# A change to a kernel

A Trainium2 kernel in raw Bass. Each change is traced through the code before it is run; then its result is given, and at the end why.

## The inputs

From the reference program:

~~~python
kernel_name = 'mk_gnn_resnorm_d4_gnn_r32_eda0b3'
~~~

The reference program's inputs, by name, type and shape:

~~~text
x: float32 [3125, 64]
src: int32 [100000]
dst: int32 [100000]
edge_attr_16: float32 [100000, 16]
edge_attr_64: float32 [100000, 64]
edge_attr_9: float32 [100000, 9]
edge_type_64: int32 [100000]
edge_weight1: float32 [100000, 1]
L0_gnn_W_l: float32 [64, 64]
L0_gnn_b_l: float32 [64]
L0_gnn_W_r: float32 [64, 64]
L0_gnn_b_r: float32 [64]
L0_gnn_W_e: float32 [16, 64]
L0_gnn_att: float32 [4, 16]
L0_gnn_bias: float32 [64]
L0_gnn_gamma: float32 [64]
L0_gnn_beta: float32 [64]
L1_gnn_Wq: float32 [64, 128]
L1_gnn_Cqk: float32 [64, 9, 128]
L1_gnn_Cv: float32 [64, 9, 128]
L1_gnn_k_w1: float32 [64, 64]
L1_gnn_k_b1: float32 [64]
L1_gnn_k_w2: float32 [64, 128]
L1_gnn_k_b2: float32 [128]
L1_gnn_v_w1: float32 [64, 64]
L1_gnn_v_b1: float32 [64]
L1_gnn_v_w2: float32 [64, 128]
L1_gnn_v_b2: float32 [128]
L1_gnn_W_out: float32 [128, 64]
L1_gnn_W_self: float32 [64, 64]
L1_gnn_gamma: float32 [64]
L1_gnn_beta: float32 [64]
L2_gnn_Wq: float32 [64, 64]
L2_gnn_bq: float32 [64]
L2_gnn_Wk: float32 [64, 64]
L2_gnn_bk: float32 [64]
L2_gnn_Wv: float32 [64, 64]
L2_gnn_bv: float32 [64]
L2_gnn_Wo: float32 [64, 64]
L2_gnn_bo: float32 [64]
L2_gnn_Wf: float32 [64, 64]
L2_gnn_bf: float32 [64]
L2_gnn_gamma: float32 [64]
L2_gnn_beta: float32 [64]
L3_gnn_basis: float32 [64, 64, 64]
L3_gnn_comp: float32 [64, 64]
L3_gnn_bias: float32 [64]
L3_gnn_res_w: float32 [64, 64]
L3_gnn_res_b: float32 [64]
L3_gnn_gamma: float32 [64]
L3_gnn_beta: float32 [64]
~~~

## The kernel

This version passes the check below. Parts that the changes do not touch are left out, as marked.

~~~python
import concourse.bass as bass
from concourse import mybir
from contextlib import ExitStack
F32 = mybir.dt.float32
I32 = mybir.dt.int32
BF16 = mybir.dt.bfloat16
F32R = mybir.dt.float32r
U16 = mybir.dt.uint16
ALU = mybir.AluOpType
ACT = mybir.ActivationFunctionType
AX = mybir.AxisListType
NODES, EDGES, D = 3125, 100000, 64
P = 128
K = 25
NP = NODES // K
NPAD = P * K
C = 8
J = 784
NCH = J // C
EPAD = P * J
RELS = 64
SH = 9
CH = 16
HEADS = [4, 8, 4, 4]
SUMS = [68, 136, 68, 64]
# ... lines 26 to 31 stand in the diff
    return 0 if t < PICK_FROM else (2, 1, 2, 1, 2)[(t - PICK_FROM) % 5]
PICKED = [(t, c) for t in range(NCH) for c in range(C - picks(t), C)]
PICK_AT = [sum(picks(q) for q in range(t)) for t in range(NCH)]
ROWS_AT = [sum(C - picks(q) for q in range(t % 4, t + 1, 4)) for t in range(NCH)]
assert len(PICKED) == 8 * BATCHES
BATCHES3 = 13
MASKS = RELS // 4
MASKED_CHUNKS = 88
LAST_MASK = [MASKED_CHUNKS * (i + 1) // BATCHES3 - 1 for i in range(BATCHES3)]
def masks_before(t):
    i = sum(last < t for last in LAST_MASK)
    if i == BATCHES3:
        return MASKS * BATCHES3
    begin = LAST_MASK[i - 1] + 1 if i else 0
    return MASKS * i + MASKS * (t - begin) // (LAST_MASK[i] + 1 - begin)
MASKS_AT = [masks_before(t) for t in range(NCH + 1)]
def columns_made():
    made, left = [0] * NCH, 0
    for t in range(NCH):
# ... lines 51 to 71 left out
def graph_kernel(nc, x, dst_shifted, src, ea16t, ea64t, ea9t, etype, ew, src8, type8, w64, we8, cfix, w1, w2, b1, b2, wout, vecs, basis,
# ... lines 73 to 83 left out
    relidx = dram("relidx", [P, J], I32)
# ... lines 85 to 89 left out
    def unique(name):
        uses[name] = uses.get(name, 0) + 1
        return name if uses[name] == 1 else f"{name}_{uses[name]}"
    top = ExitStack()
    with top:
        def sb(name, shape, dt=F32, ctx=top):
            return ctx.enter_context(nc.sbuf_tensor(unique(name), shape, dt))
# ... lines 97 to 108 left out
        END_AT = sb("END_AT", [P, K], I32)
        START_AT = sb("START_AT", [P, K], I32)
        FIRST_DST = sb("FIRST_DST", [P, 1], I32)
        CARRY_AT = sb("CARRY_AT", [P, 1], I32)
        PASS = sb("PASS", [P, 1])
        SC = [sb(f"SC{b}", [P, max(ROW), 1 + C]) for b in range(2)]
        SRC = sb("SRC", [P, J], I32)
        parked = top.enter_context(nc.semaphore("parked"))
# ... lines 117 to 121 left out
        def phase_semaphore(name):
            sem = nc.alloc_semaphore(unique(name))
# ... lines 124 to 131 left out
        class Steps:
            def __init__(self, eng, sem, base=0):
                self.eng, self.sem, self.base, self.n = eng, sem, base, 0
            def do(self, ins):
                ins.then_inc(self.sem, 1)
                self.n += 1
                return ins
            def wait(self, back=0):
                self.eng.wait_ge(self.sem, self.base + (self.n - back))
            def then(self, ins):
                self.do(ins)
# ... lines 143 to 154 left out
        def wait(eng, sem, value):
            if not isinstance(value, int) or value > 0:
                eng.wait_ge(sem, value)
                if eng is nc.sync and not isinstance(value, int):
                    eng.sem_inc(parked, 1)
# ... lines 160 to 166 left out
        spread_zeroed = top.enter_context(nc.semaphore("spread_zeroed"))
        carry_nulled = [top.enter_context(nc.semaphore(f"carry_nulled{l}")) for l in range(4)]
# ... lines 169 to 175 left out
        with ExitStack() as ctx:
            def s(name):
                return phase_semaphore(name)
            DSTX = sb("DSTX", [P, 2, J], I32, ctx)
            NEXT = sb("NEXT", [P, 2], I32, ctx)
            TYPES = sb("TYPES", [P, J], I32, ctx)
            RIDX = sb("RIDX", [P, J], I32, ctx)
            TH = sb("TH", [P, KT], I32, ctx)
# ... lines 184 to 186 left out
            AT_SEG = sb("AT_SEG", [P, KT], I32, ctx)
            GS = sb("GS", [P, KT, SEG], I32, ctx)
            ST = sb("ST", [P, 6, KT], F32, ctx)
            FB = ctx.enter_context(nc.psum_tensor(unique("FB"), [P, 512], F32))
            PR = [ctx.enter_context(nc.psum_tensor(unique(f"PR{b}"), [P, 512], F32)) for b in range(2)]
# ... lines 192 to 318 left out
        def project(weights, n_out, biases, tables, keep, spread_at=None, spread_tab=spread, width=64, relations=None, pieces=None):
            per = 512 // n_out
            units = [(k, min(per, K - k)) for k in range(0, K, per)]
            with ExitStack() as ctx:
# ... lines 323 to 330 left out
                PT = [ctx.enter_context(nc.psum_tensor(unique(f"PT{b}"), [P, 512], F32)) for b in range(2)]
                PO = [ctx.enter_context(nc.psum_tensor(unique(f"PO{b}"), [P, 512], F32)) for b in range(4)]
                if relations is not None:
                    whi_all, wlo_all = relations
                    BASIS = sb("BASIS", [64, P, 64], F32, ctx)
                    PW = [ctx.enter_context(nc.psum_tensor(unique(f"PW{b}"), [P, 512], F32)) for b in range(2)]
                    basis_in, rel_w, rel_hi, rel_lo = s("basis_in"), s("rel_w"), s("rel_hi"), s("rel_lo")
                if pieces is not None:
                    KV3, NODE_F = pieces
                    REST = sb("REST", [P, K, 128], F32, ctx)
                    NODE = sb("NODE", [P, K], I32, ctx)
# ... lines 342 to 346 left out
                with nc.Block() as block:
# ... lines 348 to 376 left out
                    def _(act):
                        for g, (k0, m) in enumerate(GROUPS):
                            act.wait_ge(t_done, g + 1)
                            nc.scalar.activation(XT[:, k0 * P:(k0 + m) * P], PT[g % 2][0:64, 0:m * P], ACT.Copy)\
                              .then_inc(t_copied, 1)
                        if pieces is not None:
                            act.wait_ge(m_copied, len(units))
                            nc.scalar.activation(KV3[:, :, 0, :], TAB[:, :, 0:128], ACT.Copy).then_inc(kv_high, 1)
                        if relations is not None:
                            for g in range(8):
                                if pieces is not None and g == 1:
                                    act.wait_ge(kv_rest, 1)
                                    nc.scalar.activation(KV3[:, :, 1, :], REST[:, :, :], ACT.Copy).then_inc(kv_middle, 1)
                                act.wait_ge(rel_w, g + 1)
                                nc.scalar.activation(whi_all[:, :, 8 * g:8 * g + 8],
                                                     PW[g % 2][:, :].rearrange("i (o r) -> i r o", o=8), ACT.Copy)\
                                  .then_inc(rel_hi, 1)
                    @block.vector
                    def _(v):
                        if doubles:
                            nc.vector.tensor_copy(XD[:, :, :], X[:, :, :].rearrange("p k f -> p (k f)").unsqueeze(2)
                                                  .to_broadcast([P, K * D, 2])).then_inc(doubled, 1)
                        for u, (k0, m) in enumerate(units):
                            v.wait_ge(m_done, u + 1)
                            nc.vector.tensor_tensor(
                                TAB[:, k0:k0 + m, :],
                                PO[u % 4][:, 0:m * n_out].rearrange("p (k n) -> p k n", k=m),
                                biases.unsqueeze(1).to_broadcast([P, m, n_out]), ALU.add).then_inc(m_copied, 1)
                        if keep is not None:
                            v.wait_ge(m_copied, len(units))
                            nc.vector.tensor_copy(KEEP[:, :, :], TAB[:, :, keep:keep + 64])\
# ... lines 408 to 414 stand in the diff
                              .then_inc(kv_rest, 1)
                        if relations is not None:
                            for g in range(8):
                                if pieces is not None and g == 2:
                                    v.wait_ge(kv_middle, 1)
                                    nc.vector.tensor_tensor(KV3[:, :, 2, :], REST[:, :, :], KV3[:, :, 1, :],
                                                            ALU.subtract).then_inc(kv_low, 1)
                                v.wait_ge(rel_hi, g + 1)
                                nc.vector.tensor_tensor(wlo_all[:, :, 8 * g:8 * g + 8],
                                                        PW[g % 2][:, :].rearrange("i (o r) -> i r o", o=8),
                                                        whi_all[:, :, 8 * g:8 * g + 8].bitcast(F32),
                                                        ALU.subtract).then_inc(rel_lo, 1)
                    @block.gpsimd
                    def _(pool):
                        if pieces is not None:
                            nc.gpsimd.iota(NODE[:, :], [[1, K]], base=0, channel_multiplier=K).then_inc(numbered, 1)
                        if spread_at is not None:
                            pool.wait_ge(spread_zeroed, 16 * BLANKS)
                            for k in range(K):
# ... lines 434 to 459 left out
        def project_relations(WHI, WLO, XG, xg_in):
            with ExitStack() as ctx:
# ... lines 462 to 467 left out
                PT = [ctx.enter_context(nc.psum_tensor(unique(f"PT{b}"), [P, 512], F32)) for b in range(2)]
                PO = [ctx.enter_context(nc.psum_tensor(unique(f"PO{b}"), [P, 512], F32)) for b in range(6)]
# ... lines 470 to 478 left out
                with nc.Block() as block:
# ... lines 480 to 533 left out
                    def _(act):
                        def high(g):
                            k0, m = GROUPS[g]
                            act.wait_ge(t_done, g + 1)
                            nc.scalar.activation(XT2[:, k0 * P:(k0 + m) * P], PT[g % 2][:, 0:m * P], ACT.Copy)\
                              .then_inc(t_high, 1)
                            nc.scalar.activation(XT[:, k0 * P:(k0 + m) * P], PT[g % 2][0:64, 0:m * P], ACT.Copy)\
# ... lines 541 to 543 left out
                        for u in range(0, K * 8, 2):
# ... lines 545 to 548 left out
                            nc.scalar.activation(YS[k % 3][:, g * 512:(g + 1) * 512], PO[u % 6][:, :], ACT.Copy)\
# ... lines 550 to 593 left out
        def row_view(tab, t):
            return tab.rearrange("(p j) f -> p j f", j=J)[:, bass.ds(t * C, C), :]
        def before(n, b):
            return n - (1 - b)
        class Edges:
            def __init__(self, ctx, layer, tables, indices, deep=2):
                self.layer, self.tables, self.indices, self.deep = layer, tables, indices, deep
                self.H, self.R = HEADS[layer], SUMS[layer]
                self.FE = self.H * CH
                self.weights = self.R > self.FE
                self.running_max = layer < 2
                self.ctx = ctx
                self.N_READY = (10, 8, 7, 7)[layer] + deep - 2
                H, R = self.H, self.R
                self.MS = [SC[b][:, R:R + H, :] for b in range(2)]
                self.IDX = {n: self.pair(f"IDX_{n}", [P, C], I32) for n in indices}
                self.G = [self.several(f"G{g}", [P, C, w]) for g, (_, w, _) in enumerate(tables)]
                if layer == 0:
# ... lines 612 to 617 stand in the diff
                    decays = ctx.enter_context(nc.psum_tensor(unique("DECAYS"), [P, 1024], F32))
                    self.DEC = [decays[:, 0:112 * (1 + C)].rearrange("p (r j) -> p r j", j=1 + C),
                                sb("DEC_REST", [P, R - 112, 1 + C], F32, ctx)]
                else:
                    self.DEC = self.pair("DEC", [P, R, 1 + C])
                self.OUT = self.several("OUT", [P, C, R + H])
                if layer == 0:
                    factors = self.bank("FACTORS")
                    self.EX = [factors[:, 2 * H * C * b:2 * H * C * (b + 1)]
                               .rearrange("p (a h j) -> p a h j", a=2, h=H) for b in range(2)]
                elif layer != 2:
                    self.EX = self.pair("EX", [P, 2, H, C])
                self.ARG = sb("ARG", [P, 2, H, C], F32, ctx)
                self.LG = sb("LG", [P, H, 1 + C], F32, ctx)
                self.BR = sb("BR", [P, H, 1 + C], F32, ctx)
                if layer != 1:
                    self.T1 = sb("T1", [P, C, self.FE], F32, ctx)
                self.idx_in = [self.sem(f"idx_in{b}") for b in range(2)]
                self.attr_in, self.stored = ([self.sem(f"{name}{d}") for d in range(deep)] for name in ("attr_in", "stored"))
                self.rows_in = [[self.sem(f"rows{g}_in{d}") for d in range(deep)] for g in range(len(tables))]
                self.ready, self.a_steps, self.b_steps = self.sem("ready"), self.sem("a_steps"), self.sem("b_steps")
                self.args_ready, self.exps_ready = self.sem("args_ready"), self.sem("exps_ready")
                self.decays_ready, self.scanned = self.sem("decays_ready"), self.sem("scanned")
                self.max_carried = self.sem("max_carried")
                if layer == 2:
                    self.sent = self.sem("sent")
                self.copied_out, self.weighted = self.sem("copied_out"), self.sem("weighted")
                if layer in (0, 2):
                    self.RAW = self.several("RAW", [P, C, 64])
                    if layer == 0:
# ... lines 648 to 657 stand in the diff
                    self.raw_turned, self.held, self.expanded = (self.sem("raw_turned"), self.sem("held"),
                                                                 self.sem("expanded"))
                    self.x_steps, self.first_in = self.sem("x_steps"), self.sem("first_in")
            def sem(self, name):
                return phase_semaphore(name)
            def pair(self, name, shape, dt=F32):
                return [sb(f"{name}{b}", shape, dt, self.ctx) for b in range(2)]
            def several(self, name, shape, dt=F32):
                return [sb(f"{name}{d}", shape, dt, self.ctx) for d in range(self.deep)]
            def place(self, t, n, b):
                return (b, n) if self.deep == 2 else (t % self.deep, t // self.deep)
            def wide(self, name, rows):
                two_banks = self.ctx.enter_context(nc.psum_tensor(unique(name), [P, 1024], F32))
                return two_banks[:, 0:rows * (1 + C)].rearrange("p (r j) -> p r j", j=1 + C)
            def bank(self, name):
                return self.ctx.enter_context(nc.psum_tensor(unique(name), [P, 512], F32))
            def constants(self, eng):
                fills = [(SC[1][:, 0:self.R, :], 0.0), (self.MS[1], NEG), (self.BR[:, :, :], NEG)]
                if self.running_max:
# ... lines 677 to 680 left out
                fills += [(self.OUT[d][:, :, self.R:], 0.0) for d in range(self.deep)]
# ... lines 682 to 693 left out
            def turn(self, act, t, n, b, first):
# ... lines 695 to 700 left out
                    else:
                        wait(act, self.expanded, t - 1)
                if self.layer == 0:
                    if first:
                        wait(act, self.first_in, 16)
                    carry = self.FIRST[:, :].unsqueeze(2) if first else self.XE[1 - b][:, :, C:C + 1]
                    nc.scalar.activation(self.XI[b][:, :, 0:1], carry, ACT.Copy)
                elif first:
                    wait(act, self.first_in, 16)
                    nc.scalar.activation(self.XI[b][:, :, 0:1], self.FIRST[:, :].unsqueeze(2), ACT.Copy)
                nc.scalar.activation(self.XI[b][:, :, 1:1 + C], self.RAW[d][:, :, :].rearrange("p j f -> p f j"),
                                     ACT.Copy).then_inc(self.raw_turned, 1)
                if self.layer == 2:
                    self.same_factors(act, t, b, first)
                else:
                    nc.scalar.activation(self.HOLD[b][:, :, 1:1 + C],
                                         SAME[:, bass.ds(t * C, C)].unsqueeze(1).to_broadcast([P, 64, C]),
                                         ACT.Copy).then_inc(self.held, 1)
            def expand(self, v, t, n, b, first):
# ... lines 720 to 725 stand in the diff
                nc.vector.tensor_tensor_scan(flat(self.XE[b][:, :, :]), flat(self.HOLD[b][:, 0:64, :]),
                                             flat(self.XI[b][:, :, :]), 0.0, ALU.mult, ALU.add)\
                    .then_inc(self.expanded, 1)
                wait(v, self.expanded, t + 1)
            def gathers(self, pool):
                def step(t, n, b, first, last):
                    wait(pool, self.idx_in[b], (n + 1) * (16 * len(self.indices)))
                    if not first:
                        if self.layer == 0:
                            wait(pool, self.weighted, t - 1)
                        else:
                            wait(pool, self.scanned, t - 1)
                    pool.sem_inc(parked, 1)
                    for c in range(C):
                        for g, (tab, _, which) in enumerate(self.tables):
                            pool.indirect_dma_start(
                                out=self.G[g][b][:, c, :], out_offset=None, in_=tab,
                                in_offset=bass.IndirectOffsetOnAxis(ap=self.IDX[which][b][:, c:c + 1], axis=0),
                            ).then_inc(self.rows_in[g][b], 16)
# ... lines 745 to 779 left out
            def sums(self, v, t, n, b, first, rows, weight=None):
                H, FE, R = self.H, self.FE, self.R
                st = Steps(v, self.b_steps, t * (1 if self.layer == 2 else 2))
                wait(v, self.decays_ready, (t + 1) * self.n_decays())
                if self.layer == 2:
                    wait(v, self.sent, t * 2 + 2)
                if weight is None:
                    w = self.EX[b][:, 1, :, :].unsqueeze(2).to_broadcast([P, H, CH, C])
                    ins = nc.vector.tensor_tensor(
                        self.MSG[:, 0:FE, 1:1 + C].rearrange("p (h c) j -> p h c j", c=CH),
                        rows.rearrange("p j (h c) -> p h c j", c=CH), w, ALU.mult)
                    if self.layer == 0:
                        ins.then_inc(self.weighted, 1)
                    else:
                        st.do(ins)
                    if self.layer == 0:
                        st.do(nc.vector.tensor_copy(self.MSG[:, FE:R, 1:1 + C], self.EX[b][:, 1, :, :]))
                else:
                    st.do(nc.vector.tensor_tensor(self.MSG[:, :, 1:1 + C], rows.rearrange("p j f -> p f j"),
                                                  weight.unsqueeze(1).to_broadcast([P, FE, C]), ALU.mult))
                if self.layer != 2:
                    st.do(nc.vector.tensor_copy(self.MSG[:, :, 0:1], SC[1 - b][:, 0:R, C:C + 1]))
# ... lines 802 to 805 left out
                nc.vector.tensor_tensor_scan(flat(SC[b][:, 0:R, :]), flat(self.DEC[b][:, :, :]),
                                             flat(self.MSG[:, :, :]), 0.0, ALU.mult, ALU.add)\
                    .then_inc(self.scanned, 1)
                wait(v, self.scanned, t + 1)
            def carry_maxima(self, act, t, b):
                nc.scalar.activation(self.LG[:, :, 0:1], self.MS[b][:, :, C:C + 1], ACT.Copy)\
# ... lines 812 to 814 left out
            def factors(self, act, t, n, b, first):
                H, FE, R = self.H, self.FE, self.R
                if self.layer == 2:
                    wait(act, self.scanned, t)
                    nc.scalar.activation(self.MSG[:, :, 0:1], SC[1 - b][:, 0:R, C:C + 1], ACT.Copy)\
                      .then_inc(self.sent, 1)
# ... lines 821 to 824 left out
                if self.running_max:
                    nc.scalar.activation(self.EX[b][:, :, :, :], self.ARG[:, :, :, :], ACT.Exp)\
# ... lines 827 to 830 left out
                    decay = self.EX[b][:, 0, :, :]
                    nc.scalar.activation(self.DEC[b][:, 0:FE, 1:1 + C].rearrange("p (h c) j -> p h c j", c=CH),
                                         decay.unsqueeze(2).to_broadcast([P, H, CH, C]), ACT.Copy)\
                      .then_inc(self.decays_ready, 1)
                    nc.scalar.activation(self.DEC[b][:, FE:R, 1:1 + C], decay, ACT.Copy)\
                      .then_inc(self.decays_ready, 1)
                    return
                if self.layer == 2:
                    nc.scalar.activation(self.XI[1 - b][:, :, 0:1], self.XE[b][:, :, C:C + 1], ACT.Copy)
                    nc.scalar.activation(self.EX[b][:, 1, :, :], self.ARG[:, 1, :, :], ACT.Exp, scale=1.0 / D ** 0.5)\
                      .then_inc(self.exps_ready, 1)
                    wait(act, self.exps_ready, t + 1)
                    nc.scalar.activation(self.MSG[:, FE:R, 1:1 + C], self.EX[b][:, 1, :, :], ACT.Copy)\
                      .then_inc(self.sent, 1)
                else:
                    self.same_factors(act, t, b, first)
            def same_factors(self, act, t, b, first):
# ... lines 848 to 850 left out
                nc.scalar.activation(self.DEC[b][:, :, 1:1 + C],
                                     SAME[:, bass.ds(t * C, C)].unsqueeze(1).to_broadcast([P, self.R, C]),
                                     ACT.Copy)\
                  .then_inc(self.decays_ready, 1)
            def store_rows(self, act, t, n, b, early):
                R, H = self.R, self.H
# ... lines 857 to 860 left out
                WD = R + H if self.running_max else R
                nc.scalar.activation(self.OUT[d][:, :, 0:WD], SC[b][:, 0:WD, 1:1 + C].rearrange("p r j -> p j r"),
                                     ACT.Copy).then_inc(self.copied_out, 1)
# ... lines 864 to 872 left out
        def edges_0():
            with ExitStack() as ctx:
# ... lines 875 to 878 left out
                HT = e.pair("HT", [P, 2, 512])
# ... lines 880 to 885 left out
                HID = ctx.enter_context(nc.psum_tensor(unique("HID"), [P, 1024], F32))
                WK = ctx.enter_context(nc.psum_tensor(unique("WK"), [P, 1024], F32))
# ... lines 888 to 895 left out
                with nc.Block() as block:
# ... lines 897 to 1000 left out
                    def _(act):
                        wait(act, e.ready, e.N_READY)
                        def breaks(t):
                            nc.scalar.activation(e.BR[:, :, 1:1 + C], BREAK[:, t * C:t * C + C].unsqueeze(1)
                                                 .to_broadcast([P, 4, C]), ACT.Copy).then_inc(broken, 1)
                        breaks(0)
                        def rectify(t, b):
# ... lines 1008 to 1010 left out
                            nc.scalar.activation(HT[b][:, :, :].rearrange("p a n -> p (a n)"), HID[:, :], ACT.Relu,
                                                 bias=B1[:, 0:1]).then_inc(rectified, 1)
                        def take_weights(t, n, b, half):
# ... lines 1014 to 1017 left out
                            nc.scalar.activation(WKV[d][:, 4 * half:4 * half + 4, :].rearrange("p c n -> p (c n)"),
                                                 WK[:, :], ACT.Copy).then_inc(wkv_out, 1)
# ... lines 1020 to 1040 left out
                    def _(v):
# ... lines 1042 to 1053 left out
                        def add_own(t, b):
                            wait(v, projected, t + 1)
                            nc.vector.tensor_tensor(T, T, e.XE[b][:, :, 1:1 + C].rearrange("p f j -> p j f"), ALU.add)\
# ... lines 1057 to 1070 left out
                            nc.vector.tensor_reduce(LG[:, :, 1:1 + C].rearrange("p h j -> p j h"),
                                                    T.rearrange("p j (h c) -> p j h c", c=CH), AX.X, ALU.add)\
                              .then_inc(proj_used, 1)
                            wait(v, proj_used, t + 1)
                            wait(v, broken, t + 1)
                            e.maxima(v, st, t, n, b, first)
                            assert st.n == 6, st.n
                        def step(t, n, b, first, last):
                            if first:
                                e.expand(v, 0, 0, 0, True)
                                add_own(0, 0)
                            logits(t, n, b, first)
                            if not last:
                                e.expand(v, t + 1, n + b, 1 - b, False)
                            e.sums(v, t, n, b, first, e.G[0][t % 4][:, :, :])
                            if not last:
                                add_own(t + 1, 1 - b)
                        all_chunks(step)
        def edges_2(src8_ap, KV3, NODE_F):
# ... lines 1090 to 1096 stand in the diff
                PICK, BACK = (ctx.enter_context(nc.psum_tensor(unique(name), [P, 8 * P], F32)) for name in ("PICK", "BACK"))
                narrowed, compared = e.sem("narrowed"), e.sem("compared")
                src8_in = [e.sem(f"src8_in{b}") for b in range(2)]
                read, taken, turned_back, placed = e.sem("read"), e.sem("taken"), e.sem("turned_back"), e.sem("placed")
                with nc.Block() as block:
                    @block.sync
                    def _(sp):
                        def load_sources(i):
                            wait(sp, narrowed, i - 1)
                            sp.dma_start(SRC8[i % 2][:, :], src8_ap[i:i + 1, :].to_broadcast([P, 8 * P]))\
                              .then_inc(src8_in[i % 2], 16)
                        load_sources(0)
                        def step(t, n, b, first, last):
                            e.load_spread(sp, t, n, b, first)
                            if t % 5 == 0 and t // 5 + 1 < BATCHES:
                                load_sources(t // 5 + 1)
                            if t >= 5:
                                e.send_rows(sp, t - 5)
                        all_chunks(step)
# ... lines 1116 to 1124 left out
                    def _(pe):
                        def pick(i, q):
                            wait(pe, compared, 5 * i + q + 1)
                            if q == 0:
                                wait(pe, taken, i)
                            for k in FIFTHS[q]:
                                for piece in range(3):
                                    for half in range(2):
                                        edges_ = slice(512 * half, 512 * half + 512)
                                        ins = nc.tensor.matmul(PICK[:, edges_], KV3[N, k, piece, :], HOT[N, k, edges_],
                                                               start=(k == 0 and piece == 0),
                                                               stop=(k == K - 1 and piece == 2))
                            ins.then_inc(read, 1)
                        def turn_back(i):
                            wait(pe, taken, i + 1)
                            wait(pe, placed, 5 * i)
                            for q in range(8):
                                ins = nc.tensor.transpose(BACK[:, q * P:(q + 1) * P], TURNED[:, q * P:(q + 1) * P],
                                                          IDENT[:, :])
                            ins.then_inc(turned_back, 1)
                        for i in range(BATCHES):
                            pick(i, 0)
                            pick(i, 1)
                            if i >= 1:
                                turn_back(i - 1)
                            for q in range(2, 5):
                                pick(i, q)
                        turn_back(BATCHES - 1)
                    @block.scalar
# ... lines 1154 to 1161 stand in the diff
                            nc.scalar.activation(TURNED[:, :], PICK[:, :], ACT.Copy).then_inc(taken, 1)
                        def place(t):
                            at, m = PICK_AT[t] % 8, picks(t)
                            wait(act, turned_back, PICK_AT[t] // 8 + 1)
                            wait(act, e.scanned, t - 3)
                            nc.scalar.activation(e.G[0][t % 4][:, C - m:C, :],
                                                 BACK[:, at * P:(at + m) * P].rearrange("p (c f) -> p c f", c=m),
                                                 ACT.Copy).then_inc(placed, 1)
                        narrow(0)
                        wait(act, e.ready, e.N_READY)
                        def step(t, n, b, first, last):
                            if first:
                                e.turn(act, t, n, b, True)
                            e.factors(act, t, n, b, first)
                            if not last:
                                e.turn(act, t + 1, n + b, 1 - b, False)
                            if t + 1 < NCH and picks(t + 1):
                                place(t + 1)
# ... lines 1180 to 1186 stand in the diff
                    def _(v):
                        def compare(at, ks):
                            i, q = divmod(at, 5)
                            if i < BATCHES:
# ... lines 1191 to 1197 stand in the diff
                        e.constants(nc.vector)
                        compare(0, FIFTHS[0])
                        compare(1, FIFTHS[1])
                        wait(v, e.ready, e.N_READY)
                        def scores(t, n, b, first):
                            st = Steps(v, e.a_steps, t * 2)
                            d = t % 4
                            wait(v, e.rows_in[0][d], ROWS_AT[t] * 16)
                            if picks(t):
                                wait(v, placed, t - PICK_FROM + 1)
                            st.then(nc.vector.tensor_tensor(e.T1[:, :, :], e.G[0][d][:, :, 0:64],
                                                            e.XE[b][:, :, 1:1 + C].rearrange("p f j -> p j f"),
                                                            ALU.mult))
                            st.then(nc.vector.tensor_reduce(e.LG[:, :, 0:C].rearrange("p h j -> p j h"),
                                                            e.T1[:, :, :].rearrange("p j (h c) -> p j h c", c=CH),
                                                            AX.X, ALU.add))
                            if not first:
                                wait(v, e.exps_ready, t)
                            nc.vector.tensor_scalar(e.ARG[:, 1, :, :], e.LG[:, :, 0:C], -5.0 * D ** 0.5, 5.0 * D ** 0.5,
# ... lines 1217 to 1225 left out
        def edges_3(WHI, WLO, XG, xg_in):
            with ExitStack() as ctx:
                e = Edges(ctx, 3, [(rel_tab, 64, "rel")], {}, 4)
                REL, rel_in = sb("REL", [P, J], I32, ctx), e.sem("rel_in")
# ... lines 1230 to 1233 left out
                CODE_OF, CODE_OF_F = sb("CODE_OF", [P, MASKS], I32, ctx), sb("CODE_OF_F", [P, MASKS], F32, ctx)
                TYPE8 = e.pair("TYPE8", [P, 8 * P], I32)
                UPPER, CODE = e.pair("UPPER", [P, 8 * P]), e.pair("CODE", [P, 8 * P])
                XM = [sb(f"XM{m}", [P, 8 * P], F32, ctx) for m in range(4)]
                TURNED = sb("TURNED", [P, 8 * P], F32, ctx)
                XT8, MADE = (ctx.enter_context(nc.psum_tensor(unique(name), [P, 1024], F32)) for name in ("XT8", "MADE"))
                BACK = e.bank("BACK")
# ... lines 1241 to 1247 left out
                with nc.Block() as block:
# ... lines 1249 to 1271 left out
                    def _(pe):
                        def turn(i):
                            wait(pe, doubled, i + 1)
                            wait(pe, masked, MASKS * i)
                            for q in range(8):
                                ins = nc.tensor.transpose(XT8[:, q * P:(q + 1) * P],
                                                          X2[:, q, :, :].rearrange("p a f -> p (a f)"), IDENT[:, :])
                            ins.then_inc(x_turned, 1)
                        def multiply(i, c):
                            wait(pe, masked, MASKS * i + c + 1)
                            for h in range(2):
                                ins = nc.tensor.matmul(MADE[:, h * 512:(h + 1) * 512],
# ... lines 1284 to 1286 left out
                            ins.then_inc(used, 1)
                        def turn_back(i):
                            wait(pe, taken, i + 1)
                            wait(pe, placed, 8 * i)
                            for q in range(8):
                                ins = nc.tensor.matmul(BACK[:, q * 64:(q + 1) * 64], TURNED[:, q * P:(q + 1) * P],
                                                       TWO[:, :], start=True, stop=True)
                            ins.then_inc(turned_back, 1)
# ... lines 1295 to 1305 left out
                    def _(act):
                        def double(i):
                            wait(act, x_turned, i)
                            nc.scalar.activation(X2[:, :, :, :], XG[:, 8 * i:8 * i + 8, :].unsqueeze(2)
                                                 .to_broadcast([P, 8, 2, 64]), ACT.Copy).then_inc(doubled, 1)
                        def place(t):
                            for j in range(MADE_AT[t], MADE_AT[t + 1]):
                                wait(act, turned_back, j // 8 + 1)
                                wait(act, e.scanned, t - 3)
                                nc.scalar.activation(e.G[0][t % 4][:, MADE_COLS[j][1], :],
                                                     BACK[:, j % 8 * 64:(j % 8 + 1) * 64], ACT.Copy)\
# ... lines 1317 to 1394 left out
        def edges_1():
            with ExitStack() as ctx:
                e = Edges(ctx, 1, [(x1_tab, 128, "src")], {})
                WKV = e.pair("WKV", [P, C, 256])
                Q = e.pair("Q", [P, C, 128])
                FIRST_Q = sb("FIRST_Q", [P, 128], F32, ctx)
                SAME_HERE = e.pair("SAME_HERE", [P, C])
                SHB, XF = e.pair("SHB", [P, 4, C * P]), e.pair("XF", [P, 4, C * P])
                SH_LAST, LAST = sb("SH_LAST", [P, C * P], F32, ctx), sb("LAST", [P, C * P], F32, ctx)
                RW = e.pair("RW", [P, C, 256])
                CF, CF_LAST = sb("CF", [P, 4, 256], F32, ctx), RW[1][:, 0, :]
                CF_HI, CF_LO = sb("CF_HI", [P, 256], F32R, ctx), sb("CF_LO", [P, 256], F32R, ctx)
                X4 = e.pair("X4", [P, C * P], F32R)
                ODD = sb("ODD", [P, 1], F32, ctx)
                odd, cf_hi, cf_lo, last_in = e.sem("odd"), e.sem("cf_hi"), e.sem("cf_lo"), e.sem("last_in")
                high, low, split, sent = e.sem("high"), e.sem("low"), e.sem("split"), e.sem("sent")
                XT = ctx.enter_context(nc.psum_tensor(unique("XT"), [P, C * P], F32))
                COLS = [ctx.enter_context(nc.psum_tensor(unique("COLS"), [P, 1024], F32)) for _ in range(2)]
# ... lines 1413 to 1422 left out
                with nc.Block() as block:
# ... lines 1424 to 1450 left out
                    def _(pool):
# ... lines 1452 to 1458 left out
                        def messages(t, n, b):
# ... lines 1460 to 1465 left out
                            nc.gpsimd.tensor_tensor(
                                e.MSG[:, 0:128, 1:1 + C].rearrange("p (h c) j -> p h c j", c=CH),
                                RW[b][:, :, 128:256].rearrange("p j (h c) -> p h c j", c=CH),
                                e.EX[b][:, 1, :, :].unsqueeze(2).to_broadcast([P, 8, CH, C]), ALU.mult)\
# ... lines 1470 to 1526 left out
                    def _(act):
                        def flags(t):
                            wait(act, q_expanded, t - 1)
                            nc.scalar.activation(SAME_HERE[t % 2][:, :], SAME[:, t * C:t * C + C], ACT.Copy)\
                              .then_inc(flagged, 1)
                        def split_last(t, b):
                            wait(act, made, t * 2 + 1)
                            wait(act, col_done, t * 2 - 2)
                            nc.scalar.activation(X4[b][:, :], LAST[:, :], ACT.Copy, scale=ODD[:, 0:1]).then_inc(high, 1)
                            wait(act, low, t + 1)
                            nc.scalar.activation(X4[b][:, :], LAST[:, :], ACT.Copy).then_inc(split, 1)
                        def send_weights(t, b):
                            nc.scalar.activation(e.MSG[:, :, 0:1], SC[1 - b][:, 0:136, C:C + 1], ACT.Copy)\
                              .then_inc(sent, 1)
                            nc.scalar.activation(e.MSG[:, 128:136, 1:1 + C], e.EX[b][:, 1, :, :], ACT.Copy)\
                              .then_inc(sent, 1)
                        def decays(t, b):
                            wait(act, e.exps_ready, t + 1)
                            wait(act, e.scanned, t)
                            decay = e.EX[b][:, 0, :, :]
                            nc.scalar.activation(e.DEC[0][:, :, 1:1 + C].rearrange("p (h c) j -> p h c j", c=CH),
                                                 decay[:, 0:7, :].unsqueeze(2).to_broadcast([P, 7, CH, C]), ACT.Copy)\
                              .then_inc(e.decays_ready, 1)
                            nc.scalar.activation(e.DEC[1][:, 0:CH, 1:1 + C],
                                                 decay[:, 7:8, :].to_broadcast([P, CH, C]), ACT.Copy)\
                              .then_inc(e.decays_ready, 1)
                            nc.scalar.activation(e.DEC[1][:, CH:CH + 8, 1:1 + C], decay, ACT.Copy)\
# ... lines 1554 to 1557 left out
                        nc.scalar.activation(CF_HI[:, :], CF_LAST, ACT.Copy).then_inc(cf_hi, 1)
# ... lines 1559 to 1561 left out
                        def step(t, n, b, first, last):
# ... lines 1563 to 1565 left out
                            nc.scalar.activation(e.BR[:, :, 1:1 + C], BREAK[:, t * C:t * C + C].unsqueeze(1)
                                                 .to_broadcast([P, 8, C]), ACT.Copy).then_inc(broken, 1)
# ... lines 1568 to 1587 left out
                    def _(v):
# ... lines 1589 to 1668 left out
                        def sums(t, n, b, first, beside):
                            wait(v, e.decays_ready, t * 3 + 3)
                            wait(v, e.scanned, t)
                            wait(v, sent, t * 2 + 2)
# ... lines 1673 to 1676 left out
                            nc.vector.tensor_tensor_scan(flat(SC[b][:, 112:136, :]), flat(e.DEC[1][:, :, :]),
                                                         flat(e.MSG[:, 112:136, :]), 0.0, ALU.mult, ALU.add)\
                              .then_inc(rest_scanned, 1)
                            beside(6)
                            nc.vector.tensor_tensor_scan(flat(SC[b][:, 0:112, :]), flat(e.DEC[0]),
                                                         flat(e.MSG[:, 0:112, :]), 0.0, ALU.mult, ALU.add)\
# ... lines 1683 to 1718 left out
        def finish_layer(layer):
            H, R, WD = HEADS[layer], SUMS[layer], ROW[layer]
            FE = H * CH
            has_weights = R > FE
# ... lines 1723 to 1725 left out
            with ExitStack() as ctx:
                def s(name):
                    return phase_semaphore(name)
                def bank(name):
                    return ctx.enter_context(nc.psum_tensor(unique(name), [P, 512], F32))
# ... lines 1731 to 1765 left out
                N = slice(0, NP)
# ... lines 1767 to 1771 left out
                with nc.Block() as block:
# ... lines 1773 to 1849 left out
                    def _(act):
# ... lines 1851 to 1853 left out
                        def merge_factors(g):
                            k0, m = MERGES[g]
                            act.wait_ge(merge_arg, g + 1)
                            for G in (GN, GC):
                                nc.scalar.activation(G[N, k0:k0 + m, R:WD], G[N, k0:k0 + m, R:WD], ACT.Exp)\
                                  .then_inc(merge_exp, 1)
                        def take_turned(g):
                            k0, m = GROUPS[g]
                            act.wait_ge(agg_t, g + 1)
                            nc.scalar.activation(
                                AT[0:FE, k0 * P:(k0 + m) * P].rearrange("p (k n) -> p k n", n=P)[:, :, N],
                                TP[g % 2][0:FE, 0:m * P].rearrange("p (k n) -> p k n", n=P)[:, :, N], ACT.Copy)\
# ... lines 1866 to 1899 left out
                    def _(v):
# ... lines 1901 to 1903 left out
                        for g in range(groups):
# ... lines 1905 to 1908 left out
                            if layer < 2:
                                m = SC[1][:, R + 4 * g:R + 4 * g + 4, C:C + 1]
# ... lines 1911 to 1940 left out
                        for g in range(groups):
# ... lines 1942 to 1946 left out
                            nv.tensor_copy(CROW[:, R + 4 * g:R + 4 * g + 4], CB[g][:, P:P + 64:CH])\
# ... lines 1948 to 1954 left out
                        def arguments(g):
                            k0, m = MERGES[g]
                            ks = slice(k0, k0 + m)
                            st.then(tt(MX[N, ks, :], GN[N, ks, R:WD], GC[N, ks, R:WD], ALU.max))
                            st.then(tt(GN[N, ks, R:WD], GN[N, ks, R:WD], MX[N, ks, :], ALU.subtract))
                            tt(GC[N, ks, R:WD], GC[N, ks, R:WD], MX[N, ks, :], ALU.subtract).then_inc(merge_arg, 1)
                        def merge(g):
# ... lines 1962 to 1965 left out
                            if layer < 2:
                                v.wait_ge(merge_exp, 2 * g + 2)
                                for G in (GN, GC):
                                    st.do(tt(G[N, ks, FE:R], G[N, ks, FE:R], G[N, ks, R:WD], ALU.mult))
                                st.wait()
                            if has_weights:
                                st.then(nv.scalar_tensor_tensor(out=MX[N, ks, :], in0=GN[N, ks, FE:R],
                                                                scalar=1.0 if layer == 2 else 1e-16,
                                                                in1=GC[N, ks, FE:R], op0=ALU.add, op1=ALU.add))
                                st.then(nv.reciprocal(MX[N, ks, :], MX[N, ks, :]))
                                st.then(tt(MX[N, ks, :], MX[N, ks, :], has.to_broadcast([NP, m, H]), ALU.mult))
                            if layer < 2:
                                for G in (GN, GC):
                                    st.do(tt(G[N, ks, R:WD], G[N, ks, R:WD], MX[N, ks, :], ALU.mult))
                                st.wait()
                                for G in (GN, GC):
                                    st.do(tt(by_head(G), by_head(G),
                                             G[N, ks, R:WD].unsqueeze(3).to_broadcast([NP, m, H, CH]), ALU.mult))
# ... lines 1984 to 1995 left out
                            total = tt(Y[N, ks, :], GN[N, ks, 0:64], over_nodes(vec(f"bias{layer}"))[:, ks, :], ALU.add)
# ... lines 1997 to 2100 left out
        NODE_F = sb("NODE_F", [P, K], F32, layer_2)
        project(wcol("Wk", "Wf"), 256, vec("bk", 4), [(kv_tab, 0, 128), (q2_tab, 128, 64)], 192,
                128, relations=(WHI, WLO), pieces=(KV3, NODE_F))
        end_phase()
        edges_2(src8, KV3, NODE_F)
# ... lines 2106 to 2110 left out
        xg_in = top.enter_context(nc.semaphore("xg_in"))
# ... lines 2112 to 2121 left out
def kernel(**inputs):
# ... lines 2123 to 2140 left out
    arrays = {
# ... lines 2142 to 2151 left out
        "src8": np.stack([padded(a["src"].astype(np.int32), EPAD).reshape(P, J)[:, t * C + c] for t, c in PICKED])
                .reshape(BATCHES, 8 * P),
# ... lines 2154 to 2178 left out
~~~

## The check

Each version is built for the chip and then run in the instruction-level simulator with its race detector on. The run must end, and the outputs must be finite and agree with the reference within bounds. A version can fail by a data race, a semaphore race, a deadlock, NaN or inf, wrong values, a read of memory that it has not written, or a refusal by the build. The simulator fills memory that was never written with NaN and refuses most reads of bytes that still belong to an earlier tile.

## Change 1, to the kernel above

~~~diff
--- before.py
+++ after.py
@@ -26,6 +26,7 @@
 ROW = [s + h for s, h in zip(SUMS, HEADS)]
 NEG = -1.0e30
 GROUPS = [(k, min(4, K - k)) for k in range(0, K, 4)]
+ID_BIAS = 4096.0
 PICK_FROM = 8
 BATCHES = (NCH - PICK_FROM) // 5
 def picks(t):
@@ -408,7 +409,7 @@
                               .then_inc(m_copied, 1)
                         if pieces is not None:
                             v.wait_ge(numbered, 1)
-                            nc.vector.tensor_copy(NODE_F[:, :], NODE[:, :])\
+                            nc.vector.tensor_scalar(NODE_F[:, :], NODE[:, :], ID_BIAS, None, ALU.add)\
                               .then_inc(numbered, 1)
                             v.wait_ge(kv_high, 1)
                             nc.vector.tensor_tensor(REST[:, :, :], TAB[:, :, 0:128], KV3[:, :, 0, :], ALU.subtract)\
@@ -612,6 +613,9 @@
                     turns = ctx.enter_context(nc.psum_tensor(unique("TURNS"), [P, 1024], F32))
                     rows_of = lambda n: turns[:, 0:n * (1 + C)].rearrange("p (r j) -> p r j", j=1 + C)
                     self.MSG, self.XI = rows_of(R), [rows_of(64)] * 2
+                elif layer == 2:
+                    three_banks = ctx.enter_context(nc.psum_tensor(unique("THREE_BANKS"), [P, 1536], F32))
+                    self.MSG = three_banks[:, 0:R * (1 + C)].rearrange("p (r j) -> p r j", j=1 + C)
                 else:
                     self.MSG = (self.wide("MSG", R) if layer > 1 else sb("MSG", [P, R, 1 + C], F32, ctx))
                 if layer == 1:
@@ -648,10 +652,10 @@
                         self.XE = self.pair("XE", [P, 64, 1 + C])
                     else:
                         self.XI = self.pair("XI", [P, 64, 1 + C])
-                        rows_and_factors = ctx.enter_context(nc.psum_tensor(unique("XE"), [P, 1024], F32))
-                        self.XE = [rows_and_factors[:, 0:64 * (1 + C)].rearrange("p (f j) -> p f j", j=1 + C)] * 2
-                        self.EX = [rows_and_factors[:, 640 + 64 * b:704 + 64 * b]
+                        self.XE = [three_banks[:, 640:640 + 64 * (1 + C)].rearrange("p (f j) -> p f j", j=1 + C)] * 2
+                        self.EX = [three_banks[:, 1280 + 64 * b:1344 + 64 * b]
                                    .rearrange("p (a h j) -> p a h j", a=2, h=H) for b in range(2)]
+                        self.IDS = ctx.enter_context(nc.psum_tensor(unique("IDS"), [P, 4 * P], F32))
                     self.HOLD = self.pair("HOLD", [P, 64, 1 + C]) if layer == 0 else self.DEC
                     self.FIRST = sb("FIRST", [P, 64], F32, ctx)
                     self.raw_in = [self.sem(f"raw_in{d}") for d in range(deep)]
@@ -720,6 +724,7 @@
                 wait(v, self.raw_turned, t + 1)
                 if self.layer == 2:
                     wait(v, self.decays_ready, t + 1)
+                    wait(v, self.sent, t * 2 + 1)
                 else:
                     wait(v, self.held, t + 1)
                 flat = lambda ap: ap.rearrange("p f j -> p (f j)")
@@ -1090,7 +1095,9 @@
             with ExitStack() as ctx:
                 e = Edges(ctx, 2, [(kv_tab, 128, "src")], {}, 4)
                 N = slice(0, NP)
-                SRC8, ID16 = e.pair("SRC8", [P, 8 * P], I32), e.pair("ID16", [P, 8 * P], U16)
+                SRC8, ID16 = e.pair("SRC8", [P, 8 * P], I32), sb("ID16", [P, 8 * P], U16, ctx)
+                packed = e.sem("packed")
+                IDS = e.IDS[:, :].bitcast(U16)
                 HOT = sb("HOT", [P, K, 8 * P], BF16, ctx)
                 FIFTHS = [range(5 * q, 5 * q + 5) for q in range(5)]
                 TURNED = sb("TURNED", [P, 8 * P], F32, ctx)
@@ -1154,8 +1161,10 @@
                     def _(act):
                         def narrow(i):
                             wait(act, src8_in[i % 2], (i // 2 + 1) * 16)
-                            wait(act, compared, 5 * (i - 1))
-                            nc.scalar.activation(ID16[i % 2][:, :], SRC8[i % 2][:, :], ACT.Copy).then_inc(narrowed, 1)
+                            wait(act, compared, 5 * i)
+                            nc.scalar.activation(ID16[:, :], SRC8[i % 2][:, :], ACT.Copy, bias=ID_BIAS).then_inc(packed, 1)
+                            wait(act, packed, i + 1)
+                            nc.scalar.activation(e.IDS[:, :], ID16[:, :].bitcast(F32), ACT.Copy).then_inc(narrowed, 1)
                         def take(i):
                             wait(act, read, 5 * i + 5)
                             wait(act, turned_back, i)
@@ -1180,7 +1189,7 @@
                             if t % 5 == 0 and 1 <= t // 5 <= BATCHES:
                                 take(t // 5 - 1)
                             e.store_rows(act, t, n, b, t < 4)
-                            if t % 5 == 1 and t // 5 + 1 < BATCHES:
+                            if t % 5 == 2 and t // 5 + 1 < BATCHES:
                                 narrow(t // 5 + 1)
                         all_chunks(step)
                     @block.vector
@@ -1191,7 +1200,7 @@
                                 wait(v, narrowed, i + 1)
                                 wait(v, read, 5 * (i - 1) + q + 1)
                                 for k in ks:
-                                    ins = nc.vector.tensor_scalar(HOT[N, k, :], ID16[i % 2][N, :], NODE_F[N, k:k + 1],
+                                    ins = nc.vector.tensor_scalar(HOT[N, k, :], IDS[N, :], NODE_F[N, k:k + 1],
                                                                   None, ALU.is_equal)
                                 if k == FIFTHS[q][-1]:
                                     ins.then_inc(compared, 1)
~~~

### Trace

1. The hunks, in order.
- `ID_BIAS = 4096.0` is added.
- `project`: `NODE_F` becomes `NODE + 4096` on VectorE, with the same `numbered` increment.
- `Edges`, layer 2: `MSG` moves into a new PSUM tensor `three_banks` [P, 1536].
- `XE` and `EX` move into `three_banks`; a new PSUM tensor `IDS` [P, 512] fp32 appears.
- `expand`, layer 2: new `wait(v, self.sent, t * 2 + 1)`.
- `edges_2`: `ID16` becomes one SBUF buffer; new semaphore `packed`; `IDS` is a U16 view of `e.IDS`.
- `narrow`: waits `compared >= 5 * i`, adds the bias, then copies `ID16` as fp32 into `e.IDS`.
- `narrow(i)` is issued at step 5i-3, not 5i-4.
- `compare` reads `IDS` from PSUM.

2. PSUM space. Before: `MSG` 2 banks, `XE` 2, `PICK` 2, `BACK` 2, total 8. After: 3 + 1 + 2 + 2 = 8 banks, 16384 bytes per partition. It fits exactly. SBUF shrinks by 2 KiB.

3. Layout of `three_banks`, 512 fp32 columns per bank. R = 68, so `MSG` is columns 0..611, banks 0 and 1. `XE` is 640..1215, banks 1 and 2. `EX[0]` is 1280..1343 and `EX[1]` is 1344..1407, both bank 2. No bytes overlap and 1408 ≤ 1536. Before, `XE` (0..575) and `EX` (640..767) already shared their second bank. The new sharing is bank 1, between `MSG` and `XE`. The Trainium skill, page "PSUM — Partial Sum Buffer", states that two engines on one bank and quadrant collide even at disjoint columns and even as two reads.

4. Who touches bank 1? `MSG` row r covers columns 9r..9r+8, so rows 57..67 lie in bank 1 and row 56 straddles. `XE` row f covers 640+9f onward, so rows 0..41 lie in bank 1 and row 42 straddles.
ScalarE in `factors(t)`, in order:
- A: writes `MSG[:, :, 0:1]`, after `wait(act, self.scanned, t)`; `sent` reaches 2t+1.
- B: reads `XE[b][:, :, C:C + 1]` into `XI[1 - b]`; banks 1 and 2; no increment.
- C: Exp into `EX[b]`; `exps_ready` reaches t+1.
- D: writes `MSG[:, FE:R, 1:1 + C]`, bank 1; `sent` reaches 2t+2.

VectorE: `expand(t)` writes `XE`; `scores(t)` reads `XE` in its first instruction; `sums(t)` writes `MSG[:, 0:FE, ...]` and scans `MSG`.

5. Order of the VectorE step. Lines 1217 to 1225 and 821 to 824 are left out. The printed waits constrain the order. `factors(t)` precedes `turn(t+1)` on ScalarE, and `expand(t+1)` waits `raw_turned >= t+2`. Exp in `factors(t)` consumes the `ARG` of `scores(t)`. `XE` is one buffer, so `expand(t+1)` follows `scores(t)`.

6. Can the new wait deadlock? `expand(0)` waits `sent >= 1`. A(0) comes after `turn(0)`, and `wait(act, scanned, 0)` is skipped, so A(0) issues unless it needs VectorE. `expand(1)` waits `sent >= 3`, which is A(1), which waits `scanned >= 1`, which is `sums(0)`. If `expand(t+1)` stood before `sums(t)`, as in `edges_0`, this would be a cycle on every run. The layer 2 counts allow the other order: `expand(t)` waits `decays_ready >= t+1`, `HOLD` is `DEC`, and `narrow` moves by one step. They fit the order `expand(t)`, `scores(t)`, `sums(t)`, or `sums(t)` before `expand(t+1)`. In that order t = 50 runs as `sums(49)`, `scanned` = 50, A(50), `sent` = 101, `expand(50)`. The printed lines show no cycle, and they do not print the order itself.

7. A against VectorE in bank 1. Without the new wait, A(t) and `expand(t)` would both be released by the scan of `sums(t-1)`. With `sent >= 2t+1`, `expand(t)` starts after A(t) completes, and `scores(t)` follows `wait(v, self.expanded, t + 1)`. Before A(t), the scan of t-1 is complete by `scanned >= t`, and `scores(t-1)` precedes that scan. At t = 97 the value is 195 of a final 196, so it is reachable.

8. Can `sent >= 2t+1` be met by another increment? D(t-1) gives 2t. A(t) is issued only after `scanned >= t`, and `sums(t-1)` waited for `sent >= 2t`. So count 2t+1 is A(t) alone, and D(t) comes behind the `exps_ready` wait.

9. B and D against VectorE. B(t) must follow `expand(t)`, and C(t) needs `ARG`; the wait for it stands in the omitted lines 821 to 824, between A and B. `ARG` is written after the `XE` read of `scores(t)` has completed through `st.then`. From there VectorE touches `MSG` only past `wait(v, self.sent, t * 2 + 2)` in `sums(t)`, which is D(t). B has no increment, but ScalarE's queue is in order and `wait(act, self.exps_ready, t + 1)` lies between B and D. `expand(t+1)` waits for `raw_turned >= t+2`, from `turn(t+1)`, issued after D(t). Bank 1 therefore alternates between the engines. In bank 2, C(t) follows `scores(t)`, and `sums(t)` reads `EX[b]` after D(t).

10. `IDS` bank. Writer: the second copy of `narrow(i)`, incrementing `narrowed`. Reader: `compare` after `wait(v, narrowed, i + 1)`. `narrow(0)` precedes `compare(0, ...)`, and all 128 partitions and 512 words are written. Overwrite: `wait(act, compared, 5 * i)` is 5 for i = 1 and 85 for i = 17 (BATCHES = 90 // 5 = 18), which covers all five fifths of batch i-1. Only VectorE increments `compared`, in order.

11. Does `narrow(1)` at the end of step 2 block VectorE? It needs compares 0..4. Two are issued before the loop; the per-step calls are omitted. At one per step from `at` = 2 at t = 0, compare 4 falls in step 2, and compare 5 in step 3 needs `narrowed >= 2`, given at the end of ScalarE step 2. If the compare stands anywhere in step 2, its needs from ScalarE are `factors(2)` at most, issued before `narrow`. Compare 9 at step 7 meets `narrow(2)` at t = 7, and compare 84 at step 82 meets `narrow(17)`. The sync side loads batch i at step 5i-5 with `narrowed >= i-1`, which is earlier.

12. `ID16` single buffer. The read after write is closed by `wait(act, packed, i + 1)`. The next write in `narrow(i+1)` waits `compared >= 5i+5`, which follows `narrowed >= i+1`, so the fp32 copy has finished reading.

13. Values. Ids 0..3124 become 4096..7220, or 0x1000..0x1C34, exact in U16. Each fp32 word has such a high half, exponent field 32..56: normal and finite, so no denormal or NaN passes through the Copy. `NODE_F` = 25p + k + 4096 is exact in fp32, so `is_equal` gives the same masks. The fill of `padded` is omitted; a small value stays normal.

14. Legality. The PSUM write is fp32, which is the 4-byte rule of the same PSUM page. That page allows VectorE reads of any dtype at element alignment. `tensor_scalar` has one PSUM tensor input and an SBUF pointer scalar. `sums` reads `EX` or `MSG` as its single PSUM input. The bias is an immediate float, which the Trainium skill, page "ScalarE: Activation LUTs", lists as an operand form of ACTIVATE.

15. Forecast. No printed line yields a fault. The riskiest new access is the VectorE write of `XE` into bank 1 beside ScalarE's write of `MSG[:, :, 0:1]`, closed by `wait(v, self.sent, t * 2 + 1)`. The remaining exposure is a deadlock through that wait if the omitted VectorE order differs from step 6, then a bank conflict resting on omitted waits. The version is expected to pass.

Verdict before the run: it passes the check (chance of passing: 66 in 100).

### Result

The version passed the check.

## Why change 1 passed

A near version failed with a data race:

~~~text
PsumBankConflict: PSUM bank conflict (core 0): DVE WRITE(THREE_BANKS) and the earlier Activation WRITE(THREE_BANKS) both use PSUM bank 1, partitions 0-31, and nothing orders them: the earlier instruction is Activation instruction #2540 and engine DVE is only synchronized with Activation instructions through #2539.
Prior Instruction I-27224 : ACT Activation out=[dt.float32@THREE_BANKS_set:[[1536, 128], [9, 68]]] in=[dt.float32@SC1_set+8:[[1296, 128], [9, 68]], 0, 1, 0] func=ActivationFunctionType.Copy  update:S[sent_2]++1
[cut]
~~~

From that version to this one:

~~~diff
--- before.py
+++ after.py
@@ -725,4 +725,5 @@
                 if self.layer == 2:
                     wait(v, self.decays_ready, t + 1)
+                    wait(v, self.sent, t * 2 + 1)
                 else:
                     wait(v, self.held, t + 1)
~~~

The weak spot is PSUM bank 1 (columns 512..1023) of `three_banks`. It now holds the tail of `MSG` (0..611) and the head of `XE` (640..1215). The Trainium skill, page "PSUM — Partial Sum Buffer", gives the rule: two engines on one bank and quadrant collide even at disjoint columns. The message applies the same rule (bank 1, partitions 0-31).

Its earlier instruction, I-27224, has step 9, count 68, reads `SC1_set+8` and increments `sent_2`. That is the carry copy into `self.MSG[:, :, 0:1]` in `factors`, whose rows 57..67 (columns 513..603) lie in bank 1. The DVE write is cut from the message; it is likely the `tensor_tensor_scan` into `XE` in `expand`.

DVE was synchronized through #2539, one short of #2540. That likely means t = 0: `same_factors` in `turn` raises `decays_ready` directly before the carry copy, and `expand` waited no further.

`wait(v, self.sent, t * 2 + 1)` closes the gap. Each step adds two to `sent`, and count 2t+1 is that copy's completion. In the original kernel both instructions stood without this wait, protected because `MSG` and `XE` were separate two-bank tensors.

On the chip, that page predicts `PSUM_COLLISION` and mostly dropped writes if the two accesses overlap in time (not run).

The trace in hindsight. Steps 3 and 7 decided it: step 3 found the new sharing of bank 1, and step 7 tied it to `wait(v, self.sent, t * 2 + 1)`, the line the near version lacked. Step 7 described the release only for t ≥ 1; the message likely shows t = 0, where the `scanned` wait is skipped.

Steps 5 and 6 inferred the unprinted VectorE order. Step 9 assumed a wait in left-out lines, step 11 assumed one compare per step, and step 13 assumed the fill of `padded`. The pass settles, in the simulator only, that no deadlock, further bank conflict or wrong value follows from them.

To carry over. When separate PSUM tensors are packed into one, map each view to 512-column fp32 banks. For every newly shared bank and quadrant, check that each pair of accesses from different engines is ordered, for example by a wait that covers the earlier instruction's completion (its own count or that of a later compute instruction of its engine), the first trip included.
